# A change to a kernel

A Trainium2 kernel in raw Bass. Each change is traced through the code before it is run; then its result is given, and at the end why.

## The inputs

From the reference program:

~~~python
kernel_name = 'mk_seq_postln_d1_jaxref_r8_af33ec'
_drawn_inputs = setup_inputs
def setup_inputs(seed: int=0):
    np.random.seed(seed)
    _w = jnp.asarray
    def _L0_attn_setup():
        import jax, jax.numpy as jnp
        import numpy as np
        B, S, D = (4, 512, 128)
        key = jax.random.key(seed)
        ks = jax.random.split(key, 7)
        scale = 1.0 / np.sqrt(D)
        return {'x': jax.random.normal(ks[0], (B, S, D), dtype=jnp.float32), 'W_in': jax.random.normal(ks[1], (D, D), dtype=jnp.float32) * scale, 'W_select': jax.random.normal(ks[2], (D, D), dtype=jnp.float32) * scale, 'W_gate': jax.random.normal(ks[3], (D, D), dtype=jnp.float32) * scale, 'W_out': jax.random.normal(ks[4], (D, D), dtype=jnp.float32) * scale, 'W_delta': jax.random.normal(ks[5], (D, D), dtype=jnp.float32) * scale, 'log_a': jax.random.normal(ks[6], (D,), dtype=jnp.float32) * 0.1}
    _L0_attn_in = _L0_attn_setup()
    def _L0_ffn_setup():
        import jax, jax.numpy as jnp
        import numpy as np
        TOPK = 8
        BN_EPS = 1e-05
        key = jax.random.key(seed)
        ks = jax.random.split(key, 5)
        b, n, d = (2, 128, 128)
        h, nk, kd = (8, 32, 128)
        ne = nk * nk
        scale = 0.02
        return {'inputs': jax.random.normal(ks[0], (b, n, d), jnp.float32), 'gamma': jnp.ones((d,), jnp.float32), 'beta': jnp.zeros((d,), jnp.float32), 'w_q': jax.random.normal(ks[1], (2 * h * kd, d), jnp.float32) * scale, 'keys': jax.random.normal(ks[2], (h, nk, 2, kd), jnp.float32) * scale, 'key_in': jax.random.normal(ks[3], (ne, d), jnp.float32) * scale, 'key_out': jax.random.normal(ks[4], (ne, d), jnp.float32) * scale}
    _L0_ffn_in = _L0_ffn_setup()
    _d = {'L0_attn_x': _L0_attn_in['x'], 'L0_attn_W_in': _L0_attn_in['W_in'], 'L0_attn_W_select': _L0_attn_in['W_select'], 'L0_attn_W_gate': _L0_attn_in['W_gate'], 'L0_attn_W_out': _L0_attn_in['W_out'], 'L0_attn_W_delta': _L0_attn_in['W_delta'], 'L0_attn_log_a': _L0_attn_in['log_a'], 'L0_ffn_gamma': _L0_ffn_in['gamma'], 'L0_ffn_beta': _L0_ffn_in['beta'], 'L0_ffn_w_q': _L0_ffn_in['w_q'], 'L0_ffn_keys': _L0_ffn_in['keys'], 'L0_ffn_key_in': _L0_ffn_in['key_in'], 'L0_ffn_key_out': _L0_ffn_in['key_out']}
    _x0 = _d['L0_attn_x']
    _d['L0_attn_x'] = jax.random.normal(jax.random.fold_in(jax.random.key(seed), 1), (4, 1024, 128), dtype=_x0.dtype)
    del _x0
    return _d
def setup_inputs(seed=0):
    import zlib
    import numpy as np
    out = dict(_drawn_inputs(seed))
    spreads = {'L0_ffn_gamma': (1.0, 0.6), 'L0_ffn_beta': (0.0, 0.8)}
    factors = {'L0_attn_log_a': 7.388,
     'L0_ffn_w_q': 8.0,
     'L0_ffn_keys': 8.0,
     'L0_ffn_key_in': 8.0,
     'L0_ffn_key_out': 8.0}
    for name, (base, spread) in spreads.items():
        noise = np.random.default_rng([zlib.crc32(name.encode()), seed]).standard_normal(out[name].shape)
        drawn = base * np.exp(spread * noise) if base else spread * noise
        out[name] = jnp.asarray(drawn.astype(out[name].dtype))
    for name, factor in factors.items():
        out[name] = (out[name] * factor).astype(out[name].dtype)
    return out
~~~

## The kernel

This version passes the check below. Parts that the changes do not touch are left out, as marked.

~~~python
from contextlib import ExitStack
import concourse.bass as bass
from concourse import mybir
ALU = mybir.AluOpType
ACT = mybir.ActivationFunctionType
AX_X = mybir.AxisListType.X
F32 = mybir.dt.float32
F16 = mybir.dt.float16
U16 = mybir.dt.uint16
U32 = mybir.dt.uint32
I32 = mybir.dt.int32
P = 128
LN_EPS = 1e-5
BN_EPS = 1e-5
W_SCALE = 2.0 ** 14
RANK = 4096.0
CODE_BASE = 128
EXP_CAP = 40.0
LAG = 2
def seqffn_kernel(nc, x, w_in, w_select, w_gate, w_out, w_delta, log_a, gamma, beta, w_q, keys,
                  key_in, key_out, out):
    B, S, D = x.shape
    H, NK, _, KD = keys.shape
    NE = NK * NK
    TOPK = 8
    T = B * S // P
    CH = 4
    CW = CH * P
    NCH = T // CH
    RING = 4
    ROW_CH = S // CW
    ROWS = 2 * H
    RH = 2 * H
    NCAND = 20
    SL = H * TOPK
    NS = T // 2
    SW = 2 * P
    NI, NJ = 64, 16
    GL = 6
    GELU_STEP = (0,) + tuple(range(1, NS - 2, 2))
    JR = NJ // 2
    assert D == P and KD == P and NK == 32 and H == 8 and NE == NI * NJ
    x_v = x.rearrange("b (n p e) d -> p (b n) e d", p=P, e=2)
    out_v = out.rearrange("b (n p e) d -> p (b n) e d", p=P, e=2)
    with ExitStack() as ctx:
        def sb(name, shape, dt=F32):
            return ctx.enter_context(nc.sbuf_tensor(name, shape, dt))
        def sem(name):
            return ctx.enter_context(nc.semaphore(name))
        psum = ctx.enter_context(nc.psum_tensor("psum", [P, 8 * 512], F32))
        def bank(i):
            return psum[:, i * 512:(i + 1) * 512]
# ... lines 53 to 66 left out
        WIDE = NCH * CW
# ... lines 68 to 105 left out
        XW, YW = P * NI // 2, P * NJ // 2
        hots = arena[:, 0:XW + 3 * YW].bitcast(F16)
        hotx = hots[:, 0:2 * XW].rearrange("p (g i s) -> p g i s", i=NI, s=2)
        hoty = hots[:, 2 * XW:2 * XW + 2 * YW].rearrange("p (g j s) -> p g j s", j=NJ, s=2)
        hotw = hots[:, 2 * XW + 2 * YW:].rearrange("p (w g j s) -> p w g j s", w=2, j=NJ, s=2)
        AW = NJ * P
        at_pn = XW + 3 * YW
        pn = arena[:, at_pn:at_pn + 3 * AW].rearrange("p (u j w) -> p u j w", u=3, j=NJ)
        at_gl = at_pn + 3 * AW
        gl = arena[:, at_gl:at_gl + GL * AW].rearrange("p (u j w) -> p u j w", u=GL, j=NJ)
# ... lines 116 to 133 left out
        b_sim, b_p, b_g = (bank(0), bank(1)), 2, (bank(4), bank(5))
# ... lines 135 to 138 left out
        names = """iota_done ld_w ld_wout ld_keys ld_experts ld_rest ld_x0 ld_x1 ld_x2 ld_x3 ld_x4 ld_x5 ld_x6 ld_x7 c_ident c_iota
            c_misc w_trn w_evac m_mm m_evac c_cols c_nega
            xT_mm xT_evac z_delta z_out zc_done e_done ln_done sp_done z_in z_sel z_gate decay_done
            sel_tanh tin_done sel_done gate_done upd_done scan_done gated y1_mm x1_sum st1_done mv1_done sd1
            rstd1_done nmr1_done             nrm nrm_act nrm_pool x1T_mm x1T_evac bst_done bmv_done bsd_done bsd_inv bsc_half bsc_mu bsc_done
            xn_done sim_mm sims_ready vals_done idx_done ixf_done cand_done top_done dif_done ex_done
            lo_done code_done dt_done sgn_done hi_done hi_copied picked_done exk_done codes_done z_done zinv_done zs_done
            wk_done whi_done wlo_done conv_done lists_mm lists_evac hoty_done hot_done
            p_mm p_evac g_mm gelu_done a_done a_tail y2_mm zf_done st2_done mv2_done sd2 rstd2_done nmr2_done
            out_done stored""".split()
        s = {n: sem(n) for n in names}
        def p_base(m, hf):
            return 0 if m * 2 + hf in (2 * NS - 3, 2 * NS - 1) else b_p
        W_GROUPS = ((0, 4), (4, 5), (5, 9), (9, 13), (13, 17))
        block = ctx.enter_context(nc.Block())
        def wait(eng, name, value):
            if value <= 0:
                return
            eng.wait_ge(s[name], value)
        def by_parity(cols):
            return cols.rearrange("d (m p e) -> d m e p", p=P, e=2)
        @block.sync
        def _(sp_eng):
            for c in range(NCH):
                sp_eng.dma_start(x1[:, c * CH:(c + 1) * CH, :].rearrange("p (m e) d -> p m e d", e=2),
                                 x_v[:, 2 * c:2 * c + 2]).then_inc(s[f"ld_x{c}"], 16)
                if c == 0:
                    for n, w in enumerate((w_delta, w_in, w_select, w_gate)):
                        sp_eng.dma_start(nat[:, n, :], w).then_inc(s["ld_w"], 16)
            for g in range(2):
                sp_eng.dma_start(nat[:, 5 + 2 * g:7 + 2 * g, :],
                                 keys[4 * g:4 * g + 4].rearrange("h k p d -> (h k) p d")).then_inc(s["ld_keys"], 16)
            sp_eng.dma_start(wq[:, :, :], w_q.rearrange("(r k) d -> k r d", k=P)).then_inc(s["ld_keys"], 16)
            for b in range(2):
                half = slice(64 * b, 64 * b + 64)
                sp_eng.dma_start(nat[half, 9:17, :],
                                 key_in.rearrange("(i c b) d -> b i c d", c=JR, b=2)[b]).then_inc(s["ld_experts"], 16)
                sp_eng.dma_start(ko[half, :, :],
                                 key_out.rearrange("(i j) d -> i j d", j=NJ)).then_inc(s["ld_experts"], 16)
            out_q = outb.rearrange("p (m e) d -> p m e d", e=2)
            for q in range(NCH - 1):
                wait(sp_eng, "out_done", q + 1)
                sp_eng.dma_start(out_v[:, 2 * q:2 * q + 2], out_q).then_inc(s["stored"], 16)
            for u in range(2):
                sp_eng.wait_ge(s["out_done"], NCH + u)
                sp_eng.dma_start(out_v[:, NS - 2 + u], out_q[:, u]).then_inc(s["stored"], 16)
            sp_eng.wait_ge(s["stored"], 16 * (NCH + 1))
        @block.gpsimd
        def _(pool):
# ... lines 188 to 198 left out
            def update(c):
                k = c % RING
                wait(pool, "sel_done", c + 1)
                wait(pool, "tin_done", c + 1)
                pool.tensor_tensor(tin[:, k], sel[:, k], tin[:, k], ALU.mult).then_inc(s["upd_done"], 1)
# ... lines 204 to 211 left out
            def candidate_sums(m):
                wait(pool, "vals_done", m * 2 + 2)
                wait(pool, "top_done", m)
                wait(pool, "dt_done", m)
                vx, vy = vals[:, 0], vals[:, 1]
                pool.tensor_tensor(cand[:, :, 0:8], vx[:, :, 0:1].to_broadcast([P, RH, 8]), vy, ALU.add)
                pool.tensor_tensor(cand[:, :, 8:12], vx[:, :, 1:2].to_broadcast([P, RH, 4]), vy[:, :, 0:4], ALU.add)
                pool.tensor_tensor(cand[:, :, 12:16].rearrange("p h (a b) -> p h a b", a=2),
                                   vx[:, :, 2:4].unsqueeze(3).to_broadcast([P, RH, 2, 2]),
                                   vy[:, :, 0:2].unsqueeze(2).to_broadcast([P, RH, 2, 2]), ALU.add)
                pool.tensor_tensor(cand[:, :, 16:20], vx[:, :, 4:8], vy[:, :, 0:1].to_broadcast([P, RH, 4]),
                                   ALU.add).then_inc(s["cand_done"], 1)
                wait(pool, "cand_done", m + 1)
                wait(pool, "ex_done", m)
                pool.tensor_tensor(dif[:, :, :], cand[:, :, :], cand[:, :, 0:1].to_broadcast([P, RH, NCAND]),
                                   ALU.subtract).then_inc(s["dif_done"], 1)
            def candidate_codes(m):
                wait(pool, "idx_done", m * 2 + 2)
                pool.tensor_copy(iyf[:, :, :], idx[:, 1])
                pool.tensor_scalar(ixf[:, :, :], idx[:, 0], float(CODE_BASE), float(NK), ALU.add, ALU.mult).then_inc(
                    s["ixf_done"], 1)
                wait(pool, "ixf_done", m + 1)
                wait(pool, "hi_done", m)
                iy = iyf[:, :, :]
                pool.tensor_tensor(code[:, :, 0:8], ixf[:, :, 0:1].to_broadcast([P, RH, 8]), iy, ALU.add)
                pool.tensor_tensor(code[:, :, 8:12], ixf[:, :, 1:2].to_broadcast([P, RH, 4]), iy[:, :, 0:4], ALU.add)
                pool.tensor_tensor(code[:, :, 12:16].rearrange("p h (a b) -> p h a b", a=2),
                                   ixf[:, :, 2:4].unsqueeze(3).to_broadcast([P, RH, 2, 2]),
                                   iy[:, :, 0:2].unsqueeze(2).to_broadcast([P, RH, 2, 2]), ALU.add)
                pool.tensor_tensor(code[:, :, 16:20], ixf[:, :, 4:8], iy[:, :, 0:1].to_broadcast([P, RH, 4]),
                                   ALU.add).then_inc(s["code_done"], 1)
            def over_eighth(m):
                wait(pool, "top_done", m + 1)
                wait(pool, "sgn_done", m)
                pool.tensor_tensor(above[:, :, :], cand[:, :, :], top[:, :, 7:8].to_broadcast([P, RH, NCAND]),
                                   ALU.subtract).then_inc(s["dt_done"], 1)
            def weights(m):
                wait(pool, "zinv_done", m + 1)
                pool.tensor_scalar(zscaled[:, :], zinv[:, :], W_SCALE, None, ALU.mult).then_inc(s["zs_done"], 1)
                wait(pool, "zs_done", m + 1)
                pool.tensor_tensor(wk[:, :, :], exk[:, :, :], zscaled[:, :].unsqueeze(2).to_broadcast([P, RH, TOPK]),
                                   ALU.mult).then_inc(s["wk_done"], 1)
                wait(pool, "lists_mm", m)
                wait(pool, "wk_done", m + 1)
                flat = wk[:, :, :].rearrange("p h k -> p (h k)")
                pool.tensor_copy(lists[:, 2, :], flat).then_inc(s["whi_done"], 1)
                wait(pool, "whi_done", m + 1)
                pool.tensor_tensor(lists[:, 3, :], flat, lists[:, 2, :], ALU.subtract).then_inc(s["wlo_done"], 1)
            def weigh(m):
                wait(pool, "p_evac", m * 2 + 2)
                wait(pool, "gelu_done", (m // 2 + 1) * JR)
                for r in range(4):
                    js = slice(4 * r, 4 * r + 4)
                    pool.tensor_tensor(gl[:, m % GL, js], pn[:, m % 3, js], gl[:, m % GL, js],
                                       ALU.mult).then_inc(s["a_done"], 1)
            for m in range(NS + 1):
                if m < NS:
                    candidate_sums(m)
                if m == NS:
                    weigh(NS - 3)
                if m >= 1:
                    weights(m - 1)
                if 3 <= m < NS:
                    weigh(m - 3)
                if m == NS:
                    weigh(NS - 2)
                if m < NS:
                    candidate_codes(m)
                    over_eighth(m)
        @block.scalar
        def _(act):
            act.dma_start(cols[:, 0:1], log_a.rearrange("(d o) -> d o", o=1)).then_inc(s["ld_rest"], 16)
            act.dma_start(cols[:, 1:2], gamma.rearrange("(d o) -> d o", o=1)).then_inc(s["ld_rest"], 16)
            act.dma_start(cols[:, 2:3], beta.rearrange("(d o) -> d o", o=1)).then_inc(s["ld_rest"], 16)
            act.dma_start(nat[:, 4, :], w_out).then_inc(s["ld_wout"], 16)
            def weights_out(g):
                lo, hi = W_GROUPS[g]
                act.wait_ge(s["w_trn"], g + 1)
                act.activation(trn[:, lo:hi, :], b_w[g][:, 0:(hi - lo) * P], ACT.Copy,
                               scale=0.25 if g == 1 else 1.0).then_inc(s["w_evac"], 1)
            act.wait_ge(s["ld_rest"], 48)
            act.activation(a_base[:, :], cols[:, 0:1], ACT.Sigmoid).then_inc(s["c_cols"], 1)
# ... lines 294 to 297 left out
            for c in range(NCH + 1):
                if c < NCH:
                    wait(act, "z_delta", c + 1)
                    act.activation(zd[:, c], b_delta[c % 2], ACT.Copy).then_inc(s["z_out"], 1)
                if c >= 1:
                    wait(act, "zc_done", c)
# ... lines 304 to 310 left out
            for c in range(NCH):
                k = c % RING
                wait(act, "z_sel", c + 1)
                wait(act, "upd_done", c + 1 - RING)
                act.activation(sel[:, k], b_sel[c % 2], ACT.Tanh, scale=0.5).then_inc(s["sel_tanh"], 1)
                wait(act, "z_in", c + 1)
                wait(act, "scan_done", c + 1 - RING)
# ... lines 318 to 349 left out
            def normed(m):
                wait(act, "sim_mm", m * 2)
                act.activation(xn[:, :, :].rearrange("d t (g e) -> d t g e", e=2),
                               x1T[:, m * SW:(m + 1) * SW].rearrange("d (e t g) -> d t g e", e=2, t=2),
                               ACT.Identity, bias=bsc[:, 1:2], scale=bsc[:, 0:1]).then_inc(s["xn_done"], 1)
            def sims_out(m):
                for t in range(2):
                    wait(act, "sim_mm", m * 2 + (t + 1))
                    wait(act, "idx_done", m * 2 - 3 + t)
                    act.activation(sims[:, m % 2, t].rearrange("p r k -> p (r k)"), b_sim[t], ACT.Copy).then_inc(
                        s["sims_ready"], 1)
            def exps(m):
                wait(act, "dif_done", m + 1)
                wait(act, "lo_done", m)
                act.activation(ex[:, :], dif[:, :, :].rearrange("p h c -> p (h c)"), ACT.Exp).then_inc(s["ex_done"], 1)
            def low_halves(m):
                wait(act, "ex_done", m + 1)
                wait(act, "picked_done", m)
                act.activation(words16[:, :, :, 0], ex16, ACT.Copy).then_inc(s["lo_done"], 1)
            def high_copied(m):
                wait(act, "hi_done", m + 1)
                wait(act, "picked_done", m)
                act.activation(words16[:, 1, :, 1], words16[:, 0, :, 1], ACT.Copy).then_inc(s["hi_copied"], 1)
            def signs(m):
                wait(act, "dt_done", m + 1)
                wait(act, "hi_done", m)
                act.activation(sgn[:, :], above[:, :, :].rearrange("p h c -> p (h c)"), ACT.Sign).then_inc(s["sgn_done"], 1)
            def convert(m):
                wait(act, "codes_done", m + 1)
                wait(act, "lists_mm", m)
                act.activation(lists[:, 0:2, :], codes[:, :, :], ACT.Copy).then_inc(s["conv_done"], 1)
            def lists_out(m):
                wait(act, "lists_mm", m + 1)
                wait(act, "hot_done", m * 2)
                act.activation(listsT[:, :, :, :].rearrange("p h f t -> p f h t"),
                               b_lists.rearrange("p (f h t) -> p f h t", f=4, h=2), ACT.Copy).then_inc(s["lists_evac"], 1)
            def p_out(m, hf):
                wait(act, "p_mm", m * 2 + hf + 1)
                if hf == 0:
                    wait(act, "a_done", (m - 2) * 4)
                src = psum[:, p_base(m, hf) * 512:(p_base(m, hf) + 2) * 512].rearrange("p (t g j) -> p j t g", t=2, j=NJ)
                dst = pn[:, m % 3].rearrange("p j (t g) -> p j t g", t=2)[:, :, :, 32 * hf:32 * hf + 32]
                act.activation(dst, src, ACT.Copy, scale=1.0 / W_SCALE).then_inc(s["p_evac"], 1)
            def gelus(q):
                wait(act, "y2_mm", q * 2 - 4)
                for r in range(JR):
                    if r == 2:
                        signs(GELU_STEP[q])
                    wait(act, "g_mm", q * JR + (r + 1))
                    act.activation(gl[:, (2 * q) % GL:(2 * q) % GL + 2, 2 * r:2 * r + 2, :].rearrange("p m j w -> p j m w"),
                                   b_g[r % 2].rearrange("p (j m w) -> p j m w", j=2, m=2), ACT.Gelu).then_inc(
                                       s["gelu_done"], 1)
            def spread2(q):
                wait(act, "mv2_done", q + 1)
                wait(act, "nmr2_done", q)
                wait(act, "out_done", q)
                act.activation(rstd2[:, :], mv2[:, :, 1], ACT.Sqrt, bias=eps[:, 0:1]).then_inc(s["sd2"], 1)
            def norm_out(q):
                wait(act, "nmr2_done", q + 1)
                wait(act, "stored", q * 16)
                for t in range(CH):
                    end = act.activation(outb[:, t, :], zf[:, t, :], ACT.Identity, bias=nmr2[:, t:t + 1],
                                         scale=rstd2[:, t:t + 1])
                end.then_inc(s["out_done"], 1)
            def spread2_half(u):
                n = slice(2 * u, 2 * u + 2)
                act.wait_ge(s["mv2_done"], NCH + u)
                act.wait_ge(s["out_done"], NCH - 1)
                act.activation(rstd2[:, n], mv2[:, n, 1], ACT.Sqrt, bias=eps[:, 0:1]).then_inc(s["sd2"], 1)
            def norm_out_half(u):
                act.wait_ge(s["nmr2_done"], NCH + u)
                act.wait_ge(s["stored"], 16 * (NCH - 1))
                for t in range(2 * u, 2 * u + 2):
                    end = act.activation(outb[:, t, :], zf[:, t, :], ACT.Identity, bias=nmr2[:, t:t + 1],
                                         scale=rstd2[:, t:t + 1])
                end.then_inc(s["out_done"], 1)
            normed(0)
            sims_out(0)
            normed(1)
            for m in range(NS + 1):
                if m >= 1:
                    high_copied(m - 1)
                if m >= 2:
                    p_out(m - 2, 0)
                if m < NS:
                    exps(m)
                if m >= 1:
                    convert(m - 1)
                if m < NS:
                    low_halves(m)
                if m >= 1:
                    lists_out(m - 1)
                if m >= 2:
                    p_out(m - 2, 1)
                if m + 1 < NS:
                    sims_out(m + 1)
                if m + 2 < NS:
                    normed(m + 2)
                if m in GELU_STEP:
                    gelus(GELU_STEP.index(m))
                if m >= 5 and m % 2:
                    spread2(m // 2 - 2)
                if m < NS and m not in GELU_STEP:
                    signs(m)
                if m >= 6 and m % 2 == 0:
                    norm_out(m // 2 - 3)
            spread2(NCH - 2)
            p_out(NS - 1, 0)
            p_out(NS - 1, 1)
            norm_out(NCH - 2)
            for u in range(2):
                spread2_half(u)
                norm_out_half(u)
        @block.vector
        def _(dve):
            dve.wait_ge(s["c_iota"], 1)
            dve.tensor_copy(iota[:, :, :], iota_i[:, :, :]).then_inc(s["iota_done"], 1)
            def evac_x(c):
                wait(dve, "xT_mm", c + 1)
                dve.tensor_copy(by_parity(xT[:, c]), b_xT[c % 2].rearrange("d (m e p) -> d m e p", m=2, e=2)).then_inc(
                    s["xT_evac"], 1)
            def capped(c):
                wait(dve, "z_out", c + 1)
                dve.tensor_scalar(ln1[:, c], zd[:, c], EXP_CAP, None, ALU.min).then_inc(s["zc_done"], 1)
            def softplus(c):
                wait(dve, "ln_done", c + 1)
                dve.scalar_tensor_tensor(out=zd[:, c], in0=ln1[:, c], scalar=1e-4, in1=zd[:, c], op0=ALU.max,
                                         op1=ALU.max).then_inc(s["sp_done"], 1)
            def scan(c):
# ... lines 479 to 482 left out
                dve.tensor_tensor_scan(states[:, k], b_decay, tin[:, k],
                                       0.0 if c % ROW_CH == 0 else states[:, k - 1, CW - 1:CW],
                                       ALU.mult, ALU.add).then_inc(s["scan_done"], 1)
            def gate_out(c):
                k = c % RING
                wait(dve, "gate_done", c + 1)
                wait(dve, "scan_done", c + 1)
                wait(dve, "y1_mm", c + 1 - RING)
                dve.scalar_tensor_tensor(out=outg[:, k], in0=gate[:, k], scalar=1.0, in1=states[:, k], op0=ALU.add,
                                         op1=ALU.mult).then_inc(s["gated"], 1)
            def add_y(c):
                wait(dve, "y1_mm", c + 1)
                mine = x1[:, c * CH:(c + 1) * CH, :]
                dve.tensor_tensor(mine, b_y1[c % 2].rearrange("p (t d) -> p t d", t=CH), mine, ALU.add).then_inc(s["x1_sum"], 1)
                wait(dve, "x1_sum", c + 1)
                for t in range(CH):
# ... lines 499 to 533 left out
            def batch_stats(c):
                wait(dve, "x1T_evac", c + 1)
                dve.bn_stats(bst[:, c, :], b_x1T[c % RING]).then_inc(s["bst_done"], 1)
# ... lines 537 to 555 left out
            def greatest(m):
                for t in range(2):
                    wait(dve, "sims_ready", m * 2 + (t + 1))
                    wait(dve, "idx_done", m * 2 - 1 + t)
                    for r in range(ROWS):
                        p, h = r // H, r % H
                        end = dve.max(vals[:, p, t * H + h, :], sims[:, m % 2, t, r, :])
                    end.then_inc(s["vals_done"], 1)
            def indices(m):
                for t in range(2):
                    wait(dve, "vals_done", m * 2 + (t + 1))
                    for r in range(ROWS):
                        p, h = r // H, r % H
                        end = dve.max_index(idx[:, p, t * H + h, :], vals[:, p, t * H + h, :], sims[:, m % 2, t, r, :])
                    end.then_inc(s["idx_done"], 1)
            def top_sums(m):
                wait(dve, "cand_done", m + 1)
                for r in range(RH):
                    end = dve.max(top[:, r, :], cand[:, r, :])
                end.then_inc(s["top_done"], 1)
            def pack(m):
                wait(dve, "code_done", m + 1)
                wait(dve, "sgn_done", m + 1)
                wait(dve, "picked_done", m)
                dve.scalar_tensor_tensor(
                    out=words16[:, 0, :, 1], in0=sgn[:, :], scalar=RANK,
                    in1=code[:, :, :].rearrange("p h c -> p (h c)"),
                    op0=ALU.mult, op1=ALU.add).then_inc(s["hi_done"], 1)
            def pick(m):
                wait(dve, "lo_done", m + 1)
                wait(dve, "hi_done", m + 1)
                for w in range(2):
                    if w == 1:
                        wait(dve, "hi_copied", m + 1)
                    for r in range(RH):
                        end = dve.max(picked[:, w, r, :], words[:, w, r, :])
                end.then_inc(s["picked_done"], 1)
            def sums_and_codes(m):
                wait(dve, "conv_done", m)
                wait(dve, "wlo_done", m)
                wait(dve, "picked_done", m + 1)
                dve.tensor_copy(exk16, picked16[:, :, :, 0]).then_inc(s["exk_done"], 1)
                dve.tensor_tensor(codes[:, :, :], picked16[:, 0, :, 1].unsqueeze(1).to_broadcast([P, 2, 2 * SL]),
                                  masks[:, :, :].to_broadcast([P, 2, 2 * SL]), ALU.bitwise_and).then_inc(
                                      s["codes_done"], 1)
                wait(dve, "exk_done", m + 1)
                dve.reduce_sum(zsum[:, :], exk[:, :, :], AX_X).then_inc(s["z_done"], 1)
                wait(dve, "z_done", m + 1)
                dve.reciprocal(zinv[:, :], zsum[:, :]).then_inc(s["zinv_done"], 1)
            def hots_of(m, hf):
                at = slice(32 * hf, 32 * hf + 32)
                def spread(f, n):
                    v = listsT[:, hf, f, :].rearrange("p (g s) -> p g s", s=2)
                    return v.unsqueeze(2).to_broadcast([P, 32, n, 2])
                wait(dve, "lists_evac", m + 1)
                dve.tensor_tensor(hoty[:, at], iota[:, NI:].unsqueeze(1).to_broadcast([P, 32, NJ, 2]),
                                  spread(1, NJ), ALU.is_equal).then_inc(s["hoty_done"], 1)
                wait(dve, "p_mm", m * 2 - 1 + hf)
                dve.tensor_tensor(hotx[:, at], iota[:, 0:NI].unsqueeze(1).to_broadcast([P, 32, NI, 2]),
                                  spread(0, NI), ALU.is_equal)
                wait(dve, "hoty_done", m * 2 + hf + 1)
                both = listsT[:, hf, 2:4, :].rearrange("p w (g s) -> p (w g) s", s=2).unsqueeze(2)
                dve.tensor_tensor(hotw[:, :, at].rearrange("p w g j s -> p w (g j s)"),
                                  hoty[:, at].rearrange("p g j s -> p (g j s)").unsqueeze(1).to_broadcast(
                                      [P, 2, 32 * NJ * 2]),
                                  both.to_broadcast([P, 64, NJ, 2]), ALU.mult).then_inc(s["hot_done"], 1)
            def residual(q):
                wait(dve, "out_done", q)
                wait(dve, "y2_mm", q * 2 + 2)
                dve.tensor_tensor(zf.rearrange("p (m e) d -> p m e d", e=2), y2.rearrange("p e m d -> p m e d"),
                                  x1[:, q * CH:(q + 1) * CH, :].rearrange("p (m e) d -> p m e d", e=2),
                                  ALU.add).then_inc(s["zf_done"], 1)
                wait(dve, "zf_done", q + 1)
                for t in range(CH):
                    end = dve.bn_stats(st2[:, t, :], zf[:, t, :])
                end.then_inc(s["st2_done"], 1)
                wait(dve, "st2_done", q + 1)
                for t in range(CH):
                    end = dve.bn_aggr(mv2[:, t, :], st2[:, t, :])
                end.then_inc(s["mv2_done"], 1)
            def scales(q):
                wait(dve, "sd2", q + 1)
                dve.reciprocal(rstd2[:, :], rstd2[:, :]).then_inc(s["rstd2_done"], 1)
                wait(dve, "rstd2_done", q + 1)
                dve.scalar_tensor_tensor(out=nmr2[:, :], in0=mv2[:, :, 0], scalar=-1.0, in1=rstd2[:, :],
                                         op0=ALU.mult, op1=ALU.mult).then_inc(s["nmr2_done"], 1)
            for m in range(NS + 1):
                if m < NS:
                    greatest(m)
                if m >= 1:
                    pack(m - 1)
                    pick(m - 1)
                    sums_and_codes(m - 1)
                if m < NS:
                    indices(m)
                    top_sums(m)
                if m >= 1:
                    hots_of(m - 1, 0)
                    if m >= 5 and m % 2:
                        residual(m // 2 - 2)
                    if m >= 6 and m % 2 == 0:
                        scales(m // 2 - 3)
                    hots_of(m - 1, 1)
            def last_residual(u):
                n = slice(2 * u, 2 * u + 2)
                dve.wait_ge(s["out_done"], NCH - 1)
                dve.wait_ge(s["y2_mm"], NS - 1 + u)
                dve.tensor_tensor(zf[:, n, :], y2[:, :, 0] if u == 0 else y_last, x1[:, T - 4 + 2 * u:T - 2 + 2 * u, :],
                                  ALU.add).then_inc(s["zf_done"], 1)
                dve.wait_ge(s["zf_done"], NCH + u)
                for t in range(2 * u, 2 * u + 2):
                    end = dve.bn_stats(st2[:, t, :], zf[:, t, :])
                end.then_inc(s["st2_done"], 1)
                dve.wait_ge(s["st2_done"], NCH + u)
                for t in range(2 * u, 2 * u + 2):
                    end = dve.bn_aggr(mv2[:, t, :], st2[:, t, :])
                end.then_inc(s["mv2_done"], 1)
            def last_scales(u):
                n = slice(2 * u, 2 * u + 2)
                dve.wait_ge(s["sd2"], NCH + u)
                dve.reciprocal(rstd2[:, n], rstd2[:, n]).then_inc(s["rstd2_done"], 1)
                dve.wait_ge(s["rstd2_done"], NCH + u)
                dve.scalar_tensor_tensor(out=nmr2[:, n], in0=mv2[:, n, 0], scalar=-1.0, in1=rstd2[:, n],
                                         op0=ALU.mult, op1=ALU.mult).then_inc(s["nmr2_done"], 1)
            residual(NCH - 2)
            dve.wait_ge(s["gelu_done"], NCH * JR)
            for hf in range(2):
                if hf == 1:
                    scales(NCH - 2)
                dve.wait_ge(s["p_evac"], (NS - 1) * 2 + hf + 1)
                at = slice(32 * hf, 32 * hf + 32)
                a = gl[:, (NS - 1) % GL].rearrange("p j (t g) -> p j t g", t=2)[:, :, :, at]
                dve.tensor_tensor(a, pn[:, (NS - 1) % 3].rearrange("p j (t g) -> p j t g", t=2)[:, :, :, at], a,
                                  ALU.mult).then_inc(s["a_tail"], 1)
            for u in range(2):
                last_residual(u)
                last_scales(u)
        @block.tensor
        def _(pe):
            def weights(g):
                lo, hi = W_GROUPS[g]
                for n in range(lo, hi):
                    end = pe.transpose(b_w[g][:, (n - lo) * P:(n - lo + 1) * P], nat[:, n, :], ident[:, :])
                end.then_inc(s["w_trn"], 1)
# ... lines 700 to 705 left out
            def project_delta(c):
                wait(pe, "xT_evac", c + 1)
                wait(pe, "z_out", c - 1)
                pe.matmul(b_delta[c % 2], trn[:, 0, :], xT[:, c], start=True, stop=True).then_inc(s["z_delta"], 1)
            def project(c, which=(2, 1, 3)):
                for n in which:
                    to, done, used = {2: (b_sel, "z_sel", "sel_tanh"), 1: (b_in, "z_in", "tin_done"),
                                      3: (b_gate, "z_gate", "gate_done")}[n]
                    wait(pe, used, c if n == 3 else c - 1)
                    pe.matmul(to[c % 2], trn[:, n, :], xT[:, c], start=True, stop=True).then_inc(s[done], 1)
            def project_out(c):
                wait(pe, "gated", c + 1)
# ... lines 718 to 770 left out
            def scores(m):
                wait(pe, "xn_done", m + 1)
                for t in range(2):
                    wait(pe, "sims_ready", m * 2 - 1 + t)
                    pe.matmul(b_sim[t], xn[:, t], msim[:, :], start=True, stop=True).then_inc(s["sim_mm"], 1)
            def lists_turned(m):
                wait(pe, "conv_done", m + 1)
                wait(pe, "wlo_done", m + 1)
                wait(pe, "lists_evac", m)
                for f in range(4):
                    end = pe.transpose(b_lists[:, f * P:(f + 1) * P], lists[:, f, :], ident16[:, :])
                end.then_inc(s["lists_mm"], 1)
            def scatter(m, hf, first=0, last=32):
                if p_base(m, hf) != b_p:
                    pe.wait_ge(s["sims_ready"], 2 * NS)
                wait(pe, "p_evac", m * 2 + hf - (1 if m * 2 + hf > 2 * NS - 4 else 0))
                wait(pe, "hot_done", m * 2 + (hf + 1))
                for k in range(first, last):
                    g = 32 * hf + k
                    for e in range(2):
                        for tile in range(2):
                            rows = slice(64 * tile, 64 * tile + 64)
                            at = (p_base(m, hf) + tile) * 512 + NJ * k
                            for part in range(2):
                                end = pe.matmul(psum[64 * e:64 * e + 64, at:at + NJ], hotx[rows, g, :, e],
                                                hotw[rows, part, g, :, e], start=(part == 0), stop=(part == 1))
                if last == 32:
                    end.then_inc(s["p_mm"], 1)
            def experts_in(q):
                tokens = x1T[:, q * CW:(q + 1) * CW].rearrange("d (m e p) -> d e m p", m=2, e=2)
                for r in range(JR):
                    wait(pe, "gelu_done", q * JR + r - 1)
                    for b in range(2):
                        for e in range(2):
                            end = pe.matmul(b_g[r % 2][64 * e:64 * e + 64, b * SW:(b + 1) * SW],
                                            trn[:, 9 + r, 64 * b:64 * b + 64], tokens[:, e], start=True, stop=True)
                    end.then_inc(s["g_mm"], 1)
            def experts_out(m):
                wait(pe, "zf_done", m // 2)
                for j in range(NJ):
                    if m < NS - 1:
                        wait(pe, "a_done", m * 4 + j // 4 + 1)
                    else:
                        pe.wait_ge(s["a_tail"], 2)
                    for e in range(2):
                        rows = slice(64 * e, 64 * e + 64)
                        end = pe.matmul(y2[:, e, m % 2] if m < NS - 1 else y_last[:, e], gl[rows, m % GL, j, :], ko[rows, j, :], start=(j == 0),
                                        stop=(j == NJ - 1))
                end.then_inc(s["y2_mm"], 1)
            scores(0)
            for m in range(NS + 1):
                if m >= 2:
                    scatter(m - 2, 1, 0, 12)
                if m >= 1:
                    lists_turned(m - 1)
                if m >= 2:
                    scatter(m - 2, 1, 12, 32)
                if m + 1 < NS:
                    scores(m + 1)
                if m in GELU_STEP:
                    experts_in(GELU_STEP.index(m))
                if m == NS:
                    wait(pe, "lists_evac", m)
                    experts_out(m - 3)
                if m >= 1:
                    scatter(m - 1, 0)
                if 3 <= m < NS:
                    wait(pe, "lists_evac", m)
                    experts_out(m - 3)
            scatter(NS - 1, 1)
            experts_out(NS - 2)
            experts_out(NS - 1)
_INS = ['L0_attn_x', 'L0_attn_W_in', 'L0_attn_W_select', 'L0_attn_W_gate', 'L0_attn_W_out', 'L0_attn_W_delta',
        'L0_attn_log_a', 'L0_ffn_gamma', 'L0_ffn_beta', 'L0_ffn_w_q', 'L0_ffn_keys', 'L0_ffn_key_in',
        'L0_ffn_key_out']
def kernel(**inputs):
# ... lines 847 to 852 left out
    for name in _INS:
        a = _np.ascontiguousarray(inputs[name])
        arrays[f"in_{name}_dram"] = a
        args.append(nc.dram_tensor(f"in_{name}_dram", a.shape, _mybir.dt.from_np(a.dtype), kind="ExternalInput").ap())
    shape = inputs['L0_attn_x'].shape
    args.append(nc.dram_tensor("out_0_dram", shape, _mybir.dt.float32, kind="ExternalOutput").ap())
# ... lines 859 to 862 left out
~~~

## The check

Each version is built for the chip and then run in the instruction-level simulator with its race detector on. The run must end, and the outputs must be finite and agree with the reference within bounds. A version can fail by a data race, a semaphore race, a deadlock, NaN or inf, wrong values, a read of memory that it has not written, or a refusal by the build. The simulator fills memory that was never written with NaN and refuses most reads of bytes that still belong to an earlier tile.

## Change 1, to the kernel above

~~~diff
--- before.py
+++ after.py
@@ -37,7 +37,7 @@
     SW = 2 * P
     NI, NJ = 64, 16
     GL = 6
-    GELU_STEP = (0,) + tuple(range(1, NS - 2, 2))
+    GELU_STEP = tuple(range(0, NS, 2))
     JR = NJ // 2
     assert D == P and KD == P and NK == 32 and H == 8 and NE == NI * NJ
     x_v = x.rearrange("b (n p e) d -> p (b n) e d", p=P, e=2)
@@ -144,11 +144,17 @@
             xn_done sim_mm sims_ready vals_done idx_done ixf_done cand_done top_done dif_done ex_done
             lo_done code_done dt_done sgn_done hi_done hi_copied picked_done exk_done codes_done z_done zinv_done zs_done
             wk_done whi_done wlo_done conv_done lists_mm lists_evac hoty_done hot_done
-            p_mm p_evac g_mm gelu_done a_done a_tail y2_mm zf_done st2_done mv2_done sd2 rstd2_done nmr2_done
+            p_mm p_evac g_mm gelu_done a_done q_mm low_out sum_done a_tail y2_mm zf_done st2_done mv2_done sd2 rstd2_done nmr2_done
             out_done stored""".split()
         s = {n: sem(n) for n in names}
-        def p_base(m, hf):
-            return 0 if m * 2 + hf in (2 * NS - 3, 2 * NS - 1) else b_p
+        LAST = 2 * NS - 3
+        quarter_base = (0, 4, 2)
+        def quarter(u, part):
+            m, hf, b = (LAST + u // 2) // 2, (LAST + u // 2) % 2, u % 2
+            at = slice(32 * hf + 16 * b, 32 * hf + 16 * b + 16)
+            sums = psum[:, quarter_base[u % 3] * 512:(quarter_base[u % 3] + 2) * 512].rearrange(
+                "p (t g w j) -> p w j t g", t=2, g=16, w=2)
+            return sums[:, part], pn[:, m % 3].rearrange("p j (t g) -> p j t g", t=2)[:, :, :, at]
         W_GROUPS = ((0, 4), (4, 5), (5, 9), (9, 13), (13, 17))
         block = ctx.enter_context(nc.Block())
         def wait(eng, name, value):
@@ -264,20 +270,23 @@
                     js = slice(4 * r, 4 * r + 4)
                     pool.tensor_tensor(gl[:, m % GL, js], pn[:, m % 3, js], gl[:, m % GL, js],
                                        ALU.mult).then_inc(s["a_done"], 1)
-            for m in range(NS + 1):
-                if m < NS:
-                    candidate_sums(m)
-                if m == NS:
-                    weigh(NS - 3)
+            for m in range(NS):
+                candidate_sums(m)
                 if m >= 1:
                     weights(m - 1)
-                if 3 <= m < NS:
+                if m >= 3:
                     weigh(m - 3)
-                if m == NS:
-                    weigh(NS - 2)
-                if m < NS:
-                    candidate_codes(m)
-                    over_eighth(m)
+                candidate_codes(m)
+                over_eighth(m)
+            weigh(NS - 3)
+            weights(NS - 1)
+            pool.wait_ge(s["hot_done"], 2 * NS)
+            pool.wait_ge(s["p_evac"], LAST)
+            for r in range(4):
+                js = slice(4 * r, 4 * r + 4)
+                a = gl[:, (NS - 2) % GL, js].rearrange("p j (t g) -> p j t g", t=2)[:, :, :, 0:32]
+                pool.tensor_tensor(a, pn[:, (NS - 2) % 3, js].rearrange("p j (t g) -> p j t g", t=2)[:, :, :, 0:32], a,
+                                   ALU.mult).then_inc(s["a_done"], 1)
         @block.scalar
         def _(act):
             act.dma_start(cols[:, 0:1], log_a.rearrange("(d o) -> d o", o=1)).then_inc(s["ld_rest"], 16)
@@ -387,13 +396,13 @@
                 wait(act, "p_mm", m * 2 + hf + 1)
                 if hf == 0:
                     wait(act, "a_done", (m - 2) * 4)
-                src = psum[:, p_base(m, hf) * 512:(p_base(m, hf) + 2) * 512].rearrange("p (t g j) -> p j t g", t=2, j=NJ)
+                src = psum[:, b_p * 512:(b_p + 2) * 512].rearrange("p (t g j) -> p j t g", t=2, j=NJ)
                 dst = pn[:, m % 3].rearrange("p j (t g) -> p j t g", t=2)[:, :, :, 32 * hf:32 * hf + 32]
                 act.activation(dst, src, ACT.Copy, scale=1.0 / W_SCALE).then_inc(s["p_evac"], 1)
             def gelus(q):
                 wait(act, "y2_mm", q * 2 - 4)
                 for r in range(JR):
-                    if r == 2:
+                    if r == 2 and q > 0:
                         signs(GELU_STEP[q])
                     wait(act, "g_mm", q * JR + (r + 1))
                     act.activation(gl[:, (2 * q) % GL:(2 * q) % GL + 2, 2 * r:2 * r + 2, :].rearrange("p m j w -> p j m w"),
@@ -426,19 +435,20 @@
             normed(0)
             sims_out(0)
             normed(1)
-            for m in range(NS + 1):
-                if m >= 1:
-                    high_copied(m - 1)
+            sims_out(1)
+            normed(2)
+            gelus(0)
+            exps(0)
+            low_halves(0)
+            signs(0)
+            for m in range(1, NS):
+                high_copied(m - 1)
                 if m >= 2:
                     p_out(m - 2, 0)
-                if m < NS:
-                    exps(m)
-                if m >= 1:
-                    convert(m - 1)
-                if m < NS:
-                    low_halves(m)
-                if m >= 1:
-                    lists_out(m - 1)
+                exps(m)
+                convert(m - 1)
+                low_halves(m)
+                lists_out(m - 1)
                 if m >= 2:
                     p_out(m - 2, 1)
                 if m + 1 < NS:
@@ -447,15 +457,24 @@
                     normed(m + 2)
                 if m in GELU_STEP:
                     gelus(GELU_STEP.index(m))
+                if m not in GELU_STEP:
+                    signs(m)
                 if m >= 5 and m % 2:
                     spread2(m // 2 - 2)
-                if m < NS and m not in GELU_STEP:
-                    signs(m)
                 if m >= 6 and m % 2 == 0:
                     norm_out(m // 2 - 3)
+            high_copied(NS - 1)
+            convert(NS - 1)
+            lists_out(NS - 1)
+            p_out(NS - 2, 0)
+            for u in range(6):
+                act.wait_ge(s["q_mm"], u + 1)
+                act.wait_ge(s["a_done"], (NS - 4 if u < 2 else NS - 3) * 4)
+                low, p = quarter(u, 1)
+                act.activation(p, low, ACT.Copy, scale=1.0 / W_SCALE).then_inc(s["low_out"], 1)
+                if u == 2:
+                    norm_out(NCH - 3)
             spread2(NCH - 2)
-            p_out(NS - 1, 0)
-            p_out(NS - 1, 1)
             norm_out(NCH - 2)
             for u in range(2):
                 spread2_half(u)
@@ -610,7 +629,10 @@
                 wait(dve, "lists_evac", m + 1)
                 dve.tensor_tensor(hoty[:, at], iota[:, NI:].unsqueeze(1).to_broadcast([P, 32, NJ, 2]),
                                   spread(1, NJ), ALU.is_equal).then_inc(s["hoty_done"], 1)
-                wait(dve, "p_mm", m * 2 - 1 + hf)
+                if m * 2 + hf == 2 * NS - 1:
+                    dve.wait_ge(s["q_mm"], 2)
+                else:
+                    wait(dve, "p_mm", m * 2 - 1 + hf)
                 dve.tensor_tensor(hotx[:, at], iota[:, 0:NI].unsqueeze(1).to_broadcast([P, 32, NI, 2]),
                                   spread(0, NI), ALU.is_equal)
                 wait(dve, "hoty_done", m * 2 + hf + 1)
@@ -625,6 +647,7 @@
                 dve.tensor_tensor(zf.rearrange("p (m e) d -> p m e d", e=2), y2.rearrange("p e m d -> p m e d"),
                                   x1[:, q * CH:(q + 1) * CH, :].rearrange("p (m e) d -> p m e d", e=2),
                                   ALU.add).then_inc(s["zf_done"], 1)
+            def stats(q):
                 wait(dve, "zf_done", q + 1)
                 for t in range(CH):
                     end = dve.bn_stats(st2[:, t, :], zf[:, t, :])
@@ -639,23 +662,32 @@
                 wait(dve, "rstd2_done", q + 1)
                 dve.scalar_tensor_tensor(out=nmr2[:, :], in0=mv2[:, :, 0], scalar=-1.0, in1=rstd2[:, :],
                                          op0=ALU.mult, op1=ALU.mult).then_inc(s["nmr2_done"], 1)
-            for m in range(NS + 1):
-                if m < NS:
-                    greatest(m)
+            for m in range(NS):
+                greatest(m)
                 if m >= 1:
                     pack(m - 1)
                     pick(m - 1)
                     sums_and_codes(m - 1)
-                if m < NS:
-                    indices(m)
-                    top_sums(m)
-                if m >= 1:
+                indices(m)
+                top_sums(m)
+                if 1 <= m < NS - 1:
                     hots_of(m - 1, 0)
                     if m >= 5 and m % 2:
                         residual(m // 2 - 2)
+                        stats(m // 2 - 2)
                     if m >= 6 and m % 2 == 0:
                         scales(m // 2 - 3)
                     hots_of(m - 1, 1)
+            residual(NCH - 3)
+            hots_of(NS - 2, 0)
+            stats(NCH - 3)
+            pack(NS - 1)
+            pick(NS - 1)
+            sums_and_codes(NS - 1)
+            hots_of(NS - 2, 1)
+            hots_of(NS - 1, 0)
+            scales(NCH - 3)
+            hots_of(NS - 1, 1)
             def last_residual(u):
                 n = slice(2 * u, 2 * u + 2)
                 dve.wait_ge(s["out_done"], NCH - 1)
@@ -677,16 +709,26 @@
                 dve.wait_ge(s["rstd2_done"], NCH + u)
                 dve.scalar_tensor_tensor(out=nmr2[:, n], in0=mv2[:, n, 0], scalar=-1.0, in1=rstd2[:, n],
                                          op0=ALU.mult, op1=ALU.mult).then_inc(s["nmr2_done"], 1)
+            def both_parts(h):
+                m, hf = (LAST + h) // 2, (LAST + h) % 2
+                for b in range(2):
+                    u = 2 * h + b
+                    dve.wait_ge(s["low_out"], u + 1)
+                    high, p = quarter(u, 0)
+                    dve.scalar_tensor_tensor(out=p, in0=high, scalar=1.0 / W_SCALE, in1=p, op0=ALU.mult,
+                                             op1=ALU.add).then_inc(s["sum_done"], 1)
+                dve.wait_ge(s["sum_done"], 2 * h + 2)
+                at = slice(32 * hf, 32 * hf + 32)
+                a = gl[:, m % GL].rearrange("p j (t g) -> p j t g", t=2)[:, :, :, at]
+                dve.tensor_tensor(a, pn[:, m % 3].rearrange("p j (t g) -> p j t g", t=2)[:, :, :, at], a,
+                                  ALU.mult).then_inc(s["a_tail"], 1)
+            dve.wait_ge(s["gelu_done"], NCH * JR)
+            both_parts(0)
             residual(NCH - 2)
-            dve.wait_ge(s["gelu_done"], NCH * JR)
-            for hf in range(2):
-                if hf == 1:
-                    scales(NCH - 2)
-                dve.wait_ge(s["p_evac"], (NS - 1) * 2 + hf + 1)
-                at = slice(32 * hf, 32 * hf + 32)
-                a = gl[:, (NS - 1) % GL].rearrange("p j (t g) -> p j t g", t=2)[:, :, :, at]
-                dve.tensor_tensor(a, pn[:, (NS - 1) % 3].rearrange("p j (t g) -> p j t g", t=2)[:, :, :, at], a,
-                                  ALU.mult).then_inc(s["a_tail"], 1)
+            stats(NCH - 2)
+            both_parts(1)
+            both_parts(2)
+            scales(NCH - 2)
             for u in range(2):
                 last_residual(u)
                 last_scales(u)
@@ -781,21 +823,41 @@
                     end = pe.transpose(b_lists[:, f * P:(f + 1) * P], lists[:, f, :], ident16[:, :])
                 end.then_inc(s["lists_mm"], 1)
             def scatter(m, hf, first=0, last=32):
-                if p_base(m, hf) != b_p:
-                    pe.wait_ge(s["sims_ready"], 2 * NS)
-                wait(pe, "p_evac", m * 2 + hf - (1 if m * 2 + hf > 2 * NS - 4 else 0))
+                wait(pe, "p_evac", m * 2 + hf)
                 wait(pe, "hot_done", m * 2 + (hf + 1))
                 for k in range(first, last):
                     g = 32 * hf + k
                     for e in range(2):
                         for tile in range(2):
                             rows = slice(64 * tile, 64 * tile + 64)
-                            at = (p_base(m, hf) + tile) * 512 + NJ * k
+                            at = (b_p + tile) * 512 + NJ * k
                             for part in range(2):
                                 end = pe.matmul(psum[64 * e:64 * e + 64, at:at + NJ], hotx[rows, g, :, e],
                                                 hotw[rows, part, g, :, e], start=(part == 0), stop=(part == 1))
                 if last == 32:
                     end.then_inc(s["p_mm"], 1)
+            def quarters(m, hf):
+                h = m * 2 + hf - LAST
+                pe.wait_ge(s["hot_done"], m * 2 + hf + 1)
+                for b in range(2):
+                    u = 2 * h + b
+                    if u == 0:
+                        pe.wait_ge(s["sims_ready"], 2 * NS)
+                    elif u == 1:
+                        pe.wait_ge(s["gelu_done"], NCH * JR)
+                    elif u == 2:
+                        pe.wait_ge(s["p_evac"], LAST)
+                    else:
+                        pe.wait_ge(s["sum_done"], u - 2)
+                    for k in range(16):
+                        g = 32 * hf + 16 * b + k
+                        for e in range(2):
+                            for tile in range(2):
+                                rows = slice(64 * tile, 64 * tile + 64)
+                                at = (quarter_base[u % 3] + tile) * 512 + 2 * NJ * k
+                                end = pe.matmul(psum[64 * e:64 * e + 64, at:at + 2 * NJ], hotx[rows, g, :, e],
+                                                hotw[rows, :, g, :, e], start=True, stop=True)
+                    end.then_inc(s["q_mm"], 1)
             def experts_in(q):
                 tokens = x1T[:, q * CW:(q + 1) * CW].rearrange("d (m e p) -> d e m p", m=2, e=2)
                 for r in range(JR):
@@ -807,18 +869,18 @@
                     end.then_inc(s["g_mm"], 1)
             def experts_out(m):
                 wait(pe, "zf_done", m // 2)
+                if m >= NS - 2:
+                    pe.wait_ge(s["a_tail"], 1 if m == NS - 2 else 3)
                 for j in range(NJ):
                     if m < NS - 1:
                         wait(pe, "a_done", m * 4 + j // 4 + 1)
-                    else:
-                        pe.wait_ge(s["a_tail"], 2)
                     for e in range(2):
                         rows = slice(64 * e, 64 * e + 64)
                         end = pe.matmul(y2[:, e, m % 2] if m < NS - 1 else y_last[:, e], gl[rows, m % GL, j, :], ko[rows, j, :], start=(j == 0),
                                         stop=(j == NJ - 1))
                 end.then_inc(s["y2_mm"], 1)
             scores(0)
-            for m in range(NS + 1):
+            for m in range(NS):
                 if m >= 2:
                     scatter(m - 2, 1, 0, 12)
                 if m >= 1:
@@ -829,15 +891,20 @@
                     scores(m + 1)
                 if m in GELU_STEP:
                     experts_in(GELU_STEP.index(m))
-                if m == NS:
+                if m == NS - 1:
                     wait(pe, "lists_evac", m)
                     experts_out(m - 3)
                 if m >= 1:
                     scatter(m - 1, 0)
-                if 3 <= m < NS:
+                if 3 <= m < NS - 1:
                     wait(pe, "lists_evac", m)
                     experts_out(m - 3)
-            scatter(NS - 1, 1)
+            lists_turned(NS - 1)
+            pe.wait_ge(s["lists_evac"], NS)
+            experts_out(NS - 3)
+            quarters(NS - 2, 1)
+            for hf in range(2):
+                quarters(NS - 1, hf)
             experts_out(NS - 2)
             experts_out(NS - 1)
 _INS = ['L0_attn_x', 'L0_attn_W_in', 'L0_attn_W_select', 'L0_attn_W_gate', 'L0_attn_W_out', 'L0_attn_W_delta',
~~~

### Trace

1. The hunks, with T=32, NCH=8, NS=16, JR=8, LAST=29.
- `GELU_STEP` becomes 0,2,…,14.
- New semaphores `q_mm`, `low_out`, `sum_done`. `p_base` gives way to `quarter` (bank pairs 0-1, 4-5, 2-3; slices of `pn`).
- Pool: loop to 15, `weigh(13)`, `weights(15)`, a half weigh of `gl[:, 2]`.
- ACT: `p_out` always reads banks 2-3; step 0 is unrolled; `signs` precedes `spread2`; six quarter copies, with `norm_out(5)` at u=2.
- DVE: `hots_of(15,1)` waits `q_mm` 2; `stats` is split from `residual`; the tail is reordered; `both_parts` is new.
- PE: `scatter` waits `p_evac` 2m+hf; `quarters` is new; the `a_tail` waits are 1 and 3; the tail is reordered.

2. Does the new gelu timing reuse `gl` too early or lock up? `gelus(q)` runs at step 2q and writes slots 2q and 2q+1 mod 6. Their last readers are `experts_out(2q-6)` and `(2q-5)`, covered by `wait(act, "y2_mm", q * 2 - 4)`. For q=3 that is 2, from PE step 4; for q=7 it is 10, from step 12. `weigh(12)` needs `gelu_done` 56, from step 12. `signs` runs once per m: 0 in the prologue, even m inside `gelus`, odd m in the loop. `sgn_done` reaches 16.

3. Prologue. `sims_out(1)` and `normed(2)` need `sim_mm` 4, from `scores(1)` in PE step 0. `gelus(0)` needs `experts_in(0)`, next on PE. None of these needs `exps(0)`, so no cycle forms.

4. Can the tail deadlock?
- `spread2(5)` needs `mv2_done` 6 from `stats(5)`. That follows `residual(5)` (`out_done` 5, `y2_mm` 12, both step 14) and `hots_of(14,0)` (`lists_evac` 15, earlier in ACT step 15; `p_mm` 27).
- `pack(15)` needs `signs(15)`, issued before `spread2(5)`.
- `lists_out(15)` needs `hot_done` 30 from `hots_of(14,1)`, which waits `lists_evac` 15 and `p_mm` 28.
- `hots_of(15,1)` needs `q_mm` 2, which needs `hot_done` 30, `sims_ready` 32, `gelu_done` 64 and, before them, `experts_out(13)` (`zf_done` 6, `a_done` 56).
- u=5 needs `sum_done` 3 from `both_parts(1)`, after `residual(6)`, which needs `out_done` 6 from `norm_out(5)` at ACT u=2 and `y2_mm` 14.
- `experts_out(14)` needs `zf_done` 7, `a_tail` 1 and `a_done` 60, the last from the four Pool tail increments after 56.
Every wait has a producer that does not depend on it.

5. Quarter banks. u=0 writes banks 0-1 after `sims_ready` 32, u=1 banks 4-5 after `gelu_done` 64, u=2 banks 2-3 after `p_evac` 29 (`p_out(14,0)` is the 29th). u=3,4,5 reuse those pairs after `sum_done` 1,2,3. ACT reads after `q_mm` u+1, and DVE reads the same banks only after `low_out` u+1. The two row tiles go to different banks through `+ tile`. Each matmul is its own group. Columns are `32*k + 16*w + j`, 16·32=512 per bank, matching `(t g w j)`. This access is ordered.

6. `pn` and `gl` in the tail. u=0,1 map to m=14, hf=1, slot 2, last read by `weigh(11)`: `a_done` 48. u=2..5 map to m=15, slot 0, last read by `weigh(12)`: 52. Both waits are printed. The ACT copy writes each `p` before DVE reads it. The Pool half weigh has no `gelu_done` wait, but `hot_done` 32 follows `q_mm` 2, which follows `pe.wait_ge(s["gelu_done"], NCH * JR)`. Pool touches g 0:32 of slot 2 and DVE g 32:64, which are disjoint. `hotx` and `hotw` half 1 are rewritten only after `q_mm` 2.

7. Is the moved `residual(5)` still clear of the lists traffic? Before, it followed `hots_of(14,0)` and so `wait(dve, "lists_evac", 15)`. Now it comes first and waits only `out_done` 5 and `y2_mm` 12. `lists_turned(14)` waits `conv_done` 15, `wlo_done` 15 and `lists_evac` 14, and `lists_out(14)` waits `lists_mm` 15 and `hot_done` 28. Neither involves `zf_done` 6. The DVE read of `y2` is therefore unordered against the PE write and the ACT read of `b_lists`. The Trainium skill, "PSUM — Partial Sum Buffer", states that two engines in one bank and quadrant collide even on disjoint columns, reads against reads included. The lines that place `y2` and `b_lists` are left out, so this is a possible bank conflict only.

8. Operand legality. The ACT copy reads `low` as [p, j, t, g], one source with three free dims, the form `p_out` uses. The `quarters` matmul streams [64, 2, 16] fp16 from SBUF into 32 PSUM columns, inside one bank. The new DVE line is `dve.scalar_tensor_tensor(out=p, in0=high, scalar=1.0 / W_SCALE, in1=p, ...)`. It has one PSUM input, which is allowed. Its patterns are:
- `high` = `sums[:, 0]`: j step 1 count 16, t step 512 count 2, g step 32 count 16. No two neighbouring dims merge, since 1≠2·512 and 512≠16·32, so three free dims remain.
- `p`: j step 128, t step 64, g step 1 count 16, also given as three free dims.
Can one instruction carry two such sources, such a destination and an fp32 immediate? The Trainium skill, "DVE: scalar operands, raw-bit mode, write accounting and state across instructions", states that the layout with three 3-D patterns has no immediate. This line needs both. The `scalar_tensor_tensor` calls in the passing code stay flatter: `pack` flattens `code` with `"p h c -> p (h c)"`, and `softplus`, `gate_out` and `scales` use one free dim as called. The 4-D DVE operations there are all `tensor_tensor` or `tensor_copy`. The Trainium skill does not say which error is raised, but the operand shape does not fit that layout together with the scalar.

9. Weighing. Counts, slot reuse and quarter banks close in steps 2 to 6. Two faults remain. The `scalar_tensor_tensor` in `both_parts`, with an unmergeable three-dim PSUM source and an immediate, is met at build time and does not depend on the schedule. The unordered `residual(5)` is met only in the run, and only if `y2` shares a bank with `b_lists`. The forecast is a refusal by the build, with a PSUM bank race as the next most likely failure should the build accept that instruction.

Verdict before the run: the build refuses it (chance of passing: 14 in 100).

### Result

The version failed with a data race.

~~~text
PsumBankConflict: PSUM bank conflict (core 0): PE WRITE(psum) and the earlier DVE READ(psum) both use PSUM bank 7, partitions 0-31, and nothing orders them: the earlier instruction is DVE instruction #2093 and engine PE is only synchronized with DVE instructions through #2044.
Prior Instruction I-4210 : DVE TensorTensor wait:S[y2_mm]>=12 out=[dt.float32@nat_set:[[2176, 128], [1, 512]]] in=[dt.float32@psum_set+3328:[[4096, 128], [128, 2], [512, 2], [1, 128]], dt.float32@x1_set+2560:[[4096, 128], [1, 512]]] op=AluOpType.add  update:S[zf_done]++1
Current Instruction I-12790 :  PE Matmult wait:S[lists_evac]>=14 out=[dt.float16@psum_set+7168:[[8192, 128], [1, 128]]] in=[dt.float16@ident16_set:[[128, 128], [1, 128]], dt.float16@lists_set:[[512, 128], [1, 128]]] start_tensor_calc=True stop_tensor_calc=True is_transpose=True tile_size=(128, 128) tile_position=(0, 0) 
~~~

## Trying a fix

Step 7 found this. DVE #2093 is `residual(5)`, waiting `y2_mm` 12; PE I-12790, waiting `lists_evac` 14, is `lists_turned(14)` writing bank 7. The repair can supply `lists_evac` 15 before that read, keeping it ahead of `hots_of(14,0)`; `conv_done` 16 already orders `lists_turned(15)` after it.

~~~diff
--- before.py
+++ after.py
@@ -679,4 +679,5 @@
                         scales(m // 2 - 3)
                     hots_of(m - 1, 1)
+            dve.wait_ge(s["lists_evac"], NS - 1)
             residual(NCH - 3)
             hots_of(NS - 2, 0)
~~~

`lists_evac` 15 follows both the PE write and the ACT read of `b_lists`, so both precede `residual(5)`. The wait needs `conv_done` 15, `wlo_done` 15 and `hot_done` 28, none of which needs `zf_done` 6, and `hots_of(14,0)` waited for the same count anyway, so no cycle forms. `residual(6)` follows `lists_evac` 16. The build accepted `both_parts`; a fault in the tail that the first one hid is the remaining risk. Chance of passing: 86 in 100.

The patched version passed the check.

The run confirms that the added wait removes the reported conflict and that the tail then completes with right values; the patched version was not run on a chip. It cures the fault: the PE write and the ACT read of `b_lists` both precede `residual(5)`. It gives up the overlap of `residual(5)` with `lists_turned(14)` and `lists_out(14)`, but keeps the call ahead of `hots_of(14,0)`. No other printed place needs the same mend.

## Why change 1 failed

The deciding rule is in the message and in the Trainium skill, "PSUM — Partial Sum Buffer": two engines in one bank and quadrant must be ordered, even on disjoint columns. Before the change, `wait(dve, "lists_evac", m + 1)` in `hots_of(14, 0)` stood in front of `residual(5)`. By that page, an overlap on a chip raises `PSUM_COLLISION` and can give the reader wrong data (not run).

The trace in hindsight. Step 8 is false. It concluded that "the operand shape does not fit that layout together with the scalar", assuming that `scalar_tensor_tensor` must use the layout without an immediate; nothing printed ties that instruction to it. Its "No two neighbouring dims merge" is false as well. 16·32 is 512, so `t` and `g` of `high` merge, and 2·64 is 128, so `j` and `t` of `p` merge: each has two free dims. The build accepted the line, and the patched version keeps it. Step 9 counted this guess as a fault and ranked it first, so its "Two faults remain" and its forecast of a refusal are false.

Step 7 named the real pair but stopped at "a possible bank conflict only". The placement lines are left out, yet the printed code made a shared bank likely. `b_sim`, `b_p` and `b_g` take banks 0-5, which leaves 6 and 7. `experts_out` writes `y2[:, e, m % 2]` from two row tiles (`rows = slice(64 * e, 64 * e + 64)`), which should not write one bank at the same time. So `y2` likely spans both banks, and `b_lists` shares one. The message confirms it: the read starts at fp32 column 3328 with a step of 512, which is banks 6 and 7, and the write starts at fp16 element 7168, which is the start of bank 7. The counts in steps 2 to 6 hold.

To carry over. When a PSUM read or write is moved ahead of a neighbouring call on its engine, list the waits inside that call that used to precede it, and count the eight banks to see which other engine's tensor shares its bank. An unordered pair traced in the code outranks a build refusal inferred from a layout that nothing ties to the instruction.
